# A change to a kernel

A Trainium2 kernel in Tile. Each change is traced through the code before it is run; then its result is given, and at the end why.

## The inputs

From the reference program:

~~~python
kernel_name = 'mk_perceiver_d1_seqx_r2_31ae89'
~~~

The reference program's inputs, by name, type and shape:

~~~text
x: float32 [16, 128, 512]
ctx_1024: float32 [16, 2048, 512]
L0_attn_Wq_down: float32 [512, 1024]
L0_attn_Wk_down: float32 [512, 1024]
L0_attn_Wv_down: float32 [512, 1024]
L0_attn_Wq_up_c: float32 [64, 16]
L0_attn_Wq_up_e: float32 [64, 16]
L0_attn_Wk_up_c: float32 [64, 16]
L0_attn_Wk_up_e: float32 [64, 16]
L0_attn_Wv_up: float32 [64, 32]
L0_attn_Wc: float32 [512, 512]
L0_ffn_Wr: float32 [8, 512]
L0_ffn_A: float32 [8, 64, 512]
L0_ffn_Bw: float32 [8, 512, 64]
~~~

## The kernel

This version passes the check below.

~~~python
import math
from contextlib import ExitStack
import numpy as np
import concourse.bass as bass
import concourse.tile as tile
from concourse import bacc, mybir
from concourse._compat import with_exitstack
from concourse.bass_utils import run_bass_kernel_spmd
F32 = mybir.dt.float32
F32R = mybir.dt.float32r
AF = mybir.ActivationFunctionType
ALU = mybir.AluOpType
AX = mybir.AxisListType
PSUM = bass.MemoryType.PSUM
DRAM = bass.MemoryType.DRAM
P = 128
B, S, V, D = 16, 128, 2048, 512
H, L, DH = 16, 64, 32
DE = DH // 2
E, R = 8, 64
KC = D // P
VC = V // 512
HC = H // 4
GB = 4
EPS = 1e-5
SCALE = 1.0 / math.sqrt(DH)
NEG = -1e30
C_ID, C_MASK, C_COS, C_SIN, C_RANK = 0, 128, 256, 272, 288
C_N = 296
POOL_T = (3, 7)
POOL_N = (3, 7)
AHEAD = 2
def constants():
    c = np.zeros((P, C_N), np.float32)
    c[:, C_ID : C_ID + P] = np.eye(P)
    c[:, C_MASK : C_MASK + P] = np.where(np.tril(np.ones((S, S), bool)), 0.0, NEG)
    inv = (1.0 / np.float32(10000.0) ** (np.arange(0, DE, 2, dtype=np.float32) / DE)).astype(np.float32)
    freqs = np.arange(S, dtype=np.float32)[:, None] * inv[None, :]
    emb = np.concatenate((freqs, freqs), axis=-1)
    c[:, C_COS : C_COS + DE] = np.cos(emb)
    c[:, C_SIN : C_SIN + DE] = np.sin(emb) * np.tile(np.array([-1.0, 1.0], np.float32), DE // 2)
    c[:, C_RANK : C_RANK + E] = np.arange(E, 0, -1)
    return c
class Split:
    def __init__(self, hi, lo):
        self.hi, self.lo = hi, lo
    def __getitem__(self, at):
        return Split(self.hi[at], self.lo[at])
    def flat(self, pattern):
        return Split(self.hi.rearrange(pattern), self.lo.rearrange(pattern))
@with_exitstack
def perceiver_block(ctx: ExitStack, tc: tile.TileContext, io: dict, out: bass.AP):
    nc = tc.nc
    const = ctx.enter_context(tc.tile_pool(name="const", bufs=1))
    sb = ctx.enter_context(tc.tile_pool(name="sb", bufs=1))
    ps = ctx.enter_context(tc.tile_pool(name="ps", bufs=1, space=PSUM))
    dram = ctx.enter_context(tc.tile_pool(name="dram", bufs=1, space=DRAM))
    BUFS = {
        "stage": 4, "ctx_hi": 5, "ctx_lo": 5, "sc": 2,
        "pT_hi": 2, "pT_lo": 2, "x": 2, "h": 1, "h1": 1, "hT_hi": 1, "hT_lo": 1, "hT1_hi": 1, "hT1_lo": 1, "x1": 3, "f2k": 2, "vv": 2,
        "qk": 1, "qT_hi": 1, "qT_lo": 1, "att": 3, "aT": 2,
    }
    def new(tag, shape, name, dt=F32):
        return sb.tile(shape, dt, tag=tag, name=name, bufs=BUFS.get(tag, 2))
    PBUFS = {
        "sc": 2, "trB": 1, "av": 1, "tr": 2, "acc": 2}
    def bank(tag, name):
        return ps.tile([P, 512], F32, tag=tag, name=name, bufs=PBUFS[tag])
    def new_split(tag, shape, name):
        return Split(
            new(f"{tag}_hi", shape, f"{name}_hi", F32R), new(f"{tag}_lo", shape, f"{name}_lo", F32R)
        )
    def split(dst, src, low=None):
        nc.scalar.copy(dst.hi, src)
        (low or nc.vector).tensor_tensor(dst.lo, src, dst.hi.bitcast(F32), ALU.subtract)
    def product(acc, a, b, start, stop):
        nc.tensor.matmul(acc, a.hi, b.hi, start=start, stop=False)
        nc.tensor.matmul(acc, a.hi, b.lo, start=False, stop=False)
        nc.tensor.matmul(acc, a.lo, b.hi, start=False, stop=stop)
    cst = const.tile([P, C_N], F32, name="cst")
    nc.sync.dma_start(cst, io["consts"])
    ident = cst[:, C_ID : C_ID + P]
    mask = cst[:, C_MASK : C_MASK + S]
    mhalf = const.tile([P, 1], F32, name="mhalf")
    nc.gpsimd.memset(mhalf, -0.5)
    kb = Split(
        const.tile([P, HC, 4, S], F32R, name="kb_hi"), const.tile([P, HC, 4, S], F32R, name="kb_lo")
    )
    nc.gpsimd.memset(kb.hi.bitcast(F32), 0.0)
    nc.gpsimd.memset(kb.lo.bitcast(F32), 0.0)
    spill = dram.tile([B, S, D], F32, name="spill")
    rest_of = dram.tile([B, S, D], F32, name="rest_of")
    w_r = const.tile([P, KC, E], F32, name="w_r")
    nc.gpsimd.dma_start(w_r, io["WrT"].rearrange("(c p) n -> p c n", p=P))
    def small(n, tag, name, parts=P):
        return new(tag, [parts, n], name)
    def layernorm(src, name, tag="h"):
        stats = small(6, "stats", f"st_{name}")
        nc.vector.bn_stats(stats, src)
        mv = small(2, "mv", f"mv_{name}")
        nc.vector.bn_aggr(mv, stats)
        rstd = small(1, "rstd", f"rs_{name}")
        nc.gpsimd.tensor_scalar_add(rstd, mv[:, 1:2], EPS)
        nc.gpsimd.tensor_tensor(rstd, rstd, mhalf, ALU.pow)
        h = new(tag, [P, D], f"h_{name}")
        nc.vector.tensor_scalar(h, src, mv[:, 0:1], rstd, ALU.subtract, ALU.mult)
        return h
    def turned(src, name, at=0, tag="tr"):
        tr = bank(tag, f"tr_{name}")
        for c in range(4):
            nc.tensor.transpose(
                tr[:, c * P : (c + 1) * P], src[:, at + c * P : at + (c + 1) * P], ident
            )
        return tr
    def blocks(tr):
        return tr.rearrange("p (c t) -> p c t", c=4)
    w = {}
    def load_weights():
        for n in "qkvc":
            w[n] = Split(
                const.tile([P, KC, D], F32R, name=f"w_{n}_hi", tag=f"w_{n}_hi", bufs=1),
                const.tile([P, KC, D], F32R, name=f"w_{n}_lo", tag=f"w_{n}_lo", bufs=1),
            ) if n != "c" else None
        ups = {}
        for n in "qkv":
            up = ups[n] = const.tile([P, 2 * DH], F32, name=f"up_{n}")
            nc.gpsimd.memset(up, 0.0)
            for j in range(2):
                rows, at = slice(j * L, (j + 1) * L), j * DH
                if n == "v":
                    nc.gpsimd.dma_start(up[rows, at : at + DH], io["Wv_up"])
                else:
                    nc.gpsimd.dma_start(up[rows, at : at + DE], io[f"W{n}_up_c"])
                    nc.gpsimd.dma_start(up[rows, at + DE : at + DH], io[f"W{n}_up_e"])
        for n in "qkv":
            down = []
            for g, part in enumerate(("hi", "lo")):
                t = const.tile([P, 4, D], F32, tag=f"w_c_{part}", name=f"down_{n}_{g}", bufs=1)
                nc.sync.dma_start(
                    t, io[f"W{n}_downT"][g * 512 : (g + 1) * 512].rearrange("(a p) c -> p a c", p=P)
                )
                down.append(t)
            yield
            for c in range(KC):
                fold = bank("acc", f"fold_{n}_{c}")
                for pair in range(H // 2):
                    nc.tensor.matmul(
                        fold[:, pair * 2 * DH : (pair + 1) * 2 * DH],
                        down[pair // 4][:, pair % 4, c * P : (c + 1) * P],
                        ups[n],
                        start=True,
                        stop=True,
                    )
                split(w[n][:, c, :], fold)
                yield
        w["c"] = Split(
            const.tile([P, KC, D], F32R, name="w_c_hi", tag="w_c_hi", bufs=1),
            const.tile([P, KC, D], F32R, name="w_c_lo", tag="w_c_lo", bufs=1),
        )
        for i in range(2):
            t = new("stage", [P, 2, D], f"wc_{i}")
            nc.sync.dma_start(t, io["Wc"].rearrange("(c p) n -> p c n", p=P)[:, 2 * i : 2 * i + 2])
            split(w["c"][:, 2 * i : 2 * i + 2, :], t)
        yield
    class Stream:
        def __init__(self, tag, source, pool_parts):
            self.tag, self.source, self.pool_parts = tag, source, pool_parts
            self.ready, self.n = {}, 0
        def get(self, k):
            while self.n < min(k + 1 + AHEAD, 2 * VC * B):
                i = self.n
                t = new("stage", [P, 2, 512], f"{self.tag}_st_{i}")
                nc.sync.dma_start(t, self.source(*divmod(i, 2 * VC)))
                s = new_split("ctx", [P, 2, 512], f"{self.tag}_{i}")
                split(s, t, nc.gpsimd if i % (2 * VC) in self.pool_parts else None)
                self.ready[i] = s
                self.n += 1
            return self.ready.pop(k)
    def source_T(b, i):
        v, half = divmod(i, 2)
        return io["ctxT"][b, half * 256 : (half + 1) * 256, v * 512 : (v + 1) * 512].rearrange(
            "(c p) n -> p c n", p=P
        )
    def source_N(b, i):
        return io["ctx"][b, i * 256 : (i + 1) * 256].rearrange("(j p) d -> p j d", p=P)
    stream_T = Stream("ctxT", source_T, POOL_T)
    stream_N = Stream("ctx", source_N, POOL_N)
    state, tokens, heads = {}, {}, {}
    def scores(b):
        x = new("x", [P, D], f"x_{b}")
        nc.sync.dma_start(x, io["x"][b])
        h = layernorm(x, f"1_{b}", "h1")
        yield
        hT = new_split("hT1", [P, KC, S], f"hT1_{b}")
        split(hT, blocks(turned(h, f"1_{b}", 0, "trB")))
        yield
        sc = []
        mx = small(VC, "mx", f"mx_{b}")
        for v in range(VC):
            acc = bank("sc", f"psc_{b}_{v}")
            if v % 2 == 0:
                sc.append(new("sc", [P, 1024], f"sc_{b}_{v}"))
            for half in range(2):
                ct = stream_T.get((b * VC + v) * 2 + half)
                for j in range(2):
                    c = 2 * half + j
                    product(acc, hT[:, c, :], ct[:, j, :], c == 0, c == KC - 1)
                if half == 1:
                    nc.vector.tensor_scalar(
                        sc[-1][:, v % 2 * 512 : (v % 2 + 1) * 512], acc, 1.0, None, ALU.mult, ALU.max,
                        accum_out=mx[:, v : v + 1],
                    )
                yield
        nm = small(1, "nm", f"nm_{b}")
        nc.vector.tensor_reduce(nm, mx, AX.X, ALU.max, negate=True)
        parts = small(2, "parts", f"parts_{b}")
        for i in range(2):
            nc.scalar.activation(sc[i], sc[i], AF.Exp, bias=nm, accum_out=parts[:, i : i + 1])
        den = small(1, "den", f"den_{b}")
        nc.gpsimd.tensor_tensor(den, parts[:, :1], parts[:, 1:], ALU.add)
        rden = small(1, "rden", f"rden_{b}")
        nc.vector.reciprocal(rden, den)
        state[b] = (sc, rden)
        yield
    def gather(b):
        sc, rden = state.pop(b)
        def turn(v):
            pT = new_split("pT", [P, 4, P], f"pT_{b}_{v}")
            split(pT, blocks(turned(sc[v // 2], f"p_{b}_{v}", v % 2 * 512, "trB")))
            return pT
        acc = bank("av", f"av_{b}")
        ahead = turn(0)
        yield
        for v in range(VC):
            now = ahead
            if v == VC - 1:
                x = new("x", [P, D], f"xx_{b}")
                nc.sync.dma_start(x, io["x"][b])
            for half in range(2):
                ct = stream_N.get((b * VC + v) * 2 + half)
                for j in range(2):
                    n = 2 * half + j
                    product(
                        acc, now[:, n, :], ct[:, j, :],
                        v == 0 and n == 0, v == VC - 1 and n == 3,
                    )
                if half == 0 and v + 1 < VC:
                    ahead = turn(v + 1)
                yield
        x1 = new("x1", [P, D], f"x1_{b}")
        nc.vector.scalar_tensor_tensor(x1, acc, rden, x, ALU.mult, ALU.add)
        tokens[b] = x1
        yield
    def project(b):
        x1 = tokens.pop(b)
        h = layernorm(x1, f"2_{b}")
        hT = new_split("hT", [P, KC, S], f"hT2_{b}")
        yield
        split(hT, blocks(turned(h, f"2_{b}")))
        yield
        qk = new("qk", [P, 2, D], f"qk_{b}")
        vv = new("vv", [P, D], f"vv_{b}")
        for i, n in enumerate("qkv"):
            acc = bank("acc", f"{n}_{b}")
            for c in range(KC):
                product(acc, hT[:, c, :], w[n][:, c, :], c == 0, c == KC - 1)
                if c == 1:
                    yield
            nc.scalar.copy(vv if n == "v" else qk[:, i, :], acc)
            if n == "k":
                e = qk.rearrange("p i (h f) -> p (i h) f", f=DH)[:, :, DE:]
                rot = new("f2k", [P, 2 * H, DE], f"rot_{b}")
                for odd in range(2):
                    nc.gpsimd.tensor_tensor(
                        rot[:, :, odd::2],
                        e[:, :, 1 - odd :: 2],
                        cst[:, None, C_SIN + odd : C_SIN + DE : 2].to_broadcast([P, 2 * H, DE // 2]),
                        ALU.mult,
                    )
                nc.vector.tensor_tensor(
                    e, e, cst[:, None, C_COS : C_COS + DE].to_broadcast([P, 2 * H, DE]), ALU.mult
                )
                nc.vector.tensor_tensor(e, e, rot, ALU.add)
            yield
        qT = new_split("qT", [P, HC, S], f"qT_{b}")
        split(qT, blocks(turned(qk[:, 0, :], f"q_{b}")))
        kT = blocks(turned(qk[:, 1, :], f"k_{b}"))
        for j in range(4):
            rows = slice(j * DH, (j + 1) * DH)
            split(kb[rows, :, j, :], kT[rows])
        heads[b] = (x1, qT, vv)
        yield
    def attend(b):
        x1, qT, vv = heads.pop(b)
        nmx = small(H, "nmx", f"nmx_{b}")
        sm = small(H, "sm", f"sm_{b}")
        rsm = small(H, "rsm", f"rsm_{b}")
        atts = []
        for c in range(HC):
            acc = bank("acc", f"pss_{b}_{c}")
            product(acc, qT[:, c, :], kb[:, c].flat("p h t -> p (h t)"), True, True)
            att = new("att", [P, 4, S], f"att_{b}_{c}")
            hs = slice(4 * c, 4 * c + 4)
            for i in range(4):
                nc.vector.tensor_tensor_reduce(
                    att[:, i, :], acc[:, i * S : (i + 1) * S], mask, 1.0, -3e38, ALU.add, ALU.max,
                    accum_out=nmx[:, 4 * c + i : 4 * c + i + 1],
                )
            nc.vector.tensor_scalar_mul(nmx[:, hs], nmx[:, hs], -SCALE)
            for i in range(4):
                at = 4 * c + i
                nc.scalar.activation(
                    att[:, i, :], att[:, i, :], AF.Exp,
                    bias=nmx[:, at : at + 1], scale=SCALE, accum_out=sm[:, at : at + 1],
                )
            nc.vector.reciprocal(rsm[:, hs], sm[:, hs])
            nc.gpsimd.tensor_tensor(
                att, att, rsm[:, hs, None].to_broadcast([P, 4, S]), ALU.mult
            )
            atts.append(att)
            yield
        acc = bank("acc", f"y_{b}")
        for c in range(HC):
            aT = new("aT", [P, 4, S], f"aT_{b}_{c}")
            nc.scalar.copy(
                aT, blocks(turned(atts[c].rearrange("p h t -> p (h t)"), f"a_{b}_{c}"))
            )
            for j in range(4):
                at = c * P + j * DH
                nc.tensor.matmul(
                    acc[j * DH : (j + 1) * DH, c * P : (c + 1) * P],
                    vv[:, at : at + DH], aT[:, j, :], start=True, stop=True,
                )
            yield
        yT = new_split("hT", [P, HC, S], f"yT_{b}")
        split(yT, blocks(acc))
        acc = bank("acc", f"o_{b}")
        yield
        for c in range(HC):
            product(acc, yT[:, c, :], w["c"][:, c, :], c == 0, c == HC - 1)
        x2 = new("f2k", [P, D], f"x2_{b}")
        nc.vector.tensor_tensor(x2, acc, x1, ALU.add)
        nc.gpsimd.dma_start(spill[b], x2)
        yield
    def load_experts():
        for n, key in (("a", "AT"), ("b", "BT")):
            w[n] = []
            for i in range(2):
                t = new("stage", [P, 2, D], f"w{n}_{i}")
                nc.sync.dma_start(t, io[key].rearrange("(c p) n -> p c n", p=P)[:, 2 * i : 2 * i + 2])
                s = new_split("ctx", [P, 2, D], f"w_{n}_{i}")
                split(s, t)
                w[n].append(s)
        yield
    def prepare(b0):
        shape = [P, KC, GB, S]
        n = "kq"[b0 // GB % 2]
        hT = Split(
            const.tile(shape, F32R, tag=f"w_{n}_hi", name=f"hT3_hi_{b0}", bufs=1),
            const.tile(shape, F32R, tag=f"w_{n}_lo", name=f"hT3_lo_{b0}", bufs=1),
        )
        first = small(KC * GB, "first", f"first_{b0}")
        for g in range(GB):
            x2 = new("x", [P, D], f"x3_{b0}_{g}")
            nc.sync.dma_start(x2, spill[b0 + g])
            h = layernorm(x2, f"3_{b0}_{g}", "h1")
            r = new("hT1_hi", [P, D], f"res_{b0}_{g}")
            nc.gpsimd.tensor_tensor(r, x2, h, ALU.add)
            nc.sync.dma_start(rest_of[b0 + g], r)
            split(hT[:, :, g, :], blocks(turned(h, f"3_{b0}_{g}", 0, "trB")))
            yield
        first = first.rearrange("p (c g) -> p c g", c=KC)
        nc.gpsimd.tensor_tensor(
            first, hT.hi[:, :, :, 0].bitcast(F32), hT.lo[:, :, :, 0].bitcast(F32), ALU.add
        )
        lg = bank("av", f"lg_{b0}")
        for c in range(KC):
            nc.tensor.matmul(
                lg[:GB, :E], first[:, c, :], w_r[:, c, :], start=(c == 0), stop=(c == KC - 1)
            )
        def tiny(n, tag):
            return sb.tile([GB, n], F32, tag=f"g_{tag}", name=f"g_{tag}_{b0}", bufs=1)
        rank = cst[:GB, C_RANK : C_RANK + E]
        z = tiny(E, "z")
        nc.vector.tensor_copy(z, lg[:GB, :E])
        top, best = [], []
        for n in range(2):
            m, key, k, one = tiny(1, f"m{n}"), tiny(E, f"key{n}"), tiny(1, f"k{n}"), tiny(E, f"one{n}")
            nc.vector.tensor_reduce(m, z, AX.X, ALU.max)
            nc.vector.scalar_tensor_tensor(key, z, m, rank, ALU.is_equal, ALU.mult)
            nc.vector.tensor_reduce(k, key, AX.X, ALU.max)
            nc.vector.tensor_scalar(one, rank, k, None, ALU.is_equal)
            top.append(m)
            best.append(one)
            if n == 0:
                rest = tiny(E, "rest")
                nc.vector.scalar_tensor_tensor(rest, one, -3e38, z, ALU.mult, ALU.add)
                z = rest
        nm, ex, dn = tiny(1, "nm"), tiny(1, "ex"), tiny(1, "dn")
        nc.vector.tensor_scalar_mul(nm, top[0], -1.0)
        nc.scalar.activation(ex, top[1], AF.Exp, bias=nm)
        nc.vector.tensor_scalar_add(dn, ex, 1.0)
        nc.vector.reciprocal(dn, dn)
        gate = tiny(E, "gate")
        nc.vector.scalar_tensor_tensor(gate, best[1], ex, best[0], ALU.mult, ALU.add)
        wide = new("hT1_lo", [GB, E, R], f"wide_{b0}")
        nc.vector.tensor_scalar(wide, gate[:, :, None].to_broadcast([GB, E, R]), dn, None, ALU.mult)
        yield
        gp = bank("av", f"gp_{b0}")
        for m in range(KC):
            nc.tensor.matmul(
                gp[:, m * GB : (m + 1) * GB],
                wide.rearrange("b e r -> b (e r)")[:, m * P : (m + 1) * P],
                ident[:GB, :GB],
                start=True,
                stop=True,
            )
        gT = small(KC * GB, "gT", f"gT_{b0}")
        nc.vector.tensor_copy(gT, gp[:, : KC * GB])
        group[b0] = (hT, gT)
        yield
    def experts(b0):
        hT, gT = group.pop(b0)
        mid = []
        for m in range(KC):
            if m % 2 == 0:
                pair = Split(
                    new("stage", [P, 2, GB, S], f"mid_hi_{b0}_{m}", F32R),
                    new("stage", [P, 2, GB, S], f"mid_lo_{b0}_{m}", F32R),
                )
            acc = bank("sc", f"mid_{b0}_{m}")
            for c in range(KC):
                product(
                    acc,
                    w["a"][c // 2][:, c % 2, m * P : (m + 1) * P],
                    hT[:, c].flat("p g t -> p (g t)"),
                    c == 0,
                    c == KC - 1,
                )
            gated = new("pT_lo", [P, GB, S], f"gated_{b0}_{m}")
            nc.vector.tensor_tensor(
                gated,
                acc.rearrange("p (g t) -> p g t", g=GB),
                gT[:, m * GB : (m + 1) * GB, None].to_broadcast([P, GB, S]),
                ALU.mult,
            )
            split(pair[:, m % 2], gated)
            mid.append(pair[:, m % 2])
            yield
        for g in range(GB):
            acc = bank("sc", f"ffn_{b0}_{g}")
            for m in range(KC):
                product(acc, mid[m][:, g, :], w["b"][m // 2][:, m % 2, :], m == 0, m == KC - 1)
            res = new("pT_hi", [P, D], f"back_{b0}_{g}")
            nc.sync.dma_start(res, rest_of[b0 + g])
            o = new("vv", [P, D], f"out_{b0}_{g}")
            nc.vector.tensor_tensor(o, acc, res, ALU.add)
            nc.gpsimd.dma_start(out[b0 + g], o)
            yield
    def run(jobs):
        steps = []
        for n, (g, count, start, end) in enumerate(jobs):
            steps += [(start + (k + 0.5) / count * (end - start), n, g) for k in range(count)]
            steps.append((end, n, g))
        for _, _, g in sorted(steps, key=lambda s: s[:2]):
            next(g, None)
        for g, *_ in jobs:
            for _ in g:
                raise AssertionError("a job has more steps than it said")
    group = {}
    folding = load_weights()
    jobs = [(folding, 16, 0.0, 1.6)]
    for b in range(B):
        jobs += [
            (scores(b), 11, b - 0.25, b + 1.0),
            (gather(b), 10, b + 1.1, b + 2.15),
            (project(b), 9, b + 2.25, b + 3.0),
            (attend(b), 10, b + 3.1, b + 4.0),
        ]
    t = B + 1.2
    jobs.append((load_experts(), 1, t, t))
    for n in range(B // GB):
        jobs.append((prepare(n * GB), 7, t, t + 0.4))
        t = max(t + 0.4, B + 1.5)
        jobs.append((experts(n * GB), 9, t, t + 0.5))
        t += 0.1 if n + 2 < B // GB else 1.0
    run(jobs)
def kernel(**inputs):
    def laid(a):
        return np.ascontiguousarray(a)
    p = {k.removeprefix("L0_attn_").removeprefix("L0_ffn_"): np.asarray(v) for k, v in inputs.items()}
    arrays = {
        "x": laid(p["x"]),
        "ctx": laid(p["ctx_1024"]),
        "ctxT": laid(p["ctx_1024"].transpose(0, 2, 1)),
        "Wq_downT": laid(p["Wq_down"].T),
        "Wk_downT": laid(p["Wk_down"].T),
        "Wv_downT": laid(p["Wv_down"].T),
        "Wq_up_c": laid(p["Wq_up_c"]),
        "Wq_up_e": laid(p["Wq_up_e"]),
        "Wk_up_c": laid(p["Wk_up_c"]),
        "Wk_up_e": laid(p["Wk_up_e"]),
        "Wv_up": laid(p["Wv_up"]),
        "Wc": laid(p["Wc"]),
        "WrT": laid(p["Wr"].T),
        "AT": laid(p["A"].reshape(E * R, D).T),
        "BT": laid(p["Bw"].transpose(0, 2, 1).reshape(E * R, D)),
        "consts": constants(),
    }
    nc = bacc.Bacc("TRN2", target_bir_lowering=False, num_devices=1)
    io = {
        n: nc.dram_tensor(f"in_{n}_dram", a.shape, F32, kind="ExternalInput").ap()
        for n, a in arrays.items()
    }
    out = nc.dram_tensor("out_0_dram", (B, S, D), F32, kind="ExternalOutput").ap()
    with tile.TileContext(nc, schedule_with_timeline_sim=True) as tc:
        perceiver_block(tc, io, out)
    r = run_bass_kernel_spmd(nc, [{f"in_{n}_dram": a for n, a in arrays.items()}], core_ids=[0])
    return r.results[0]["out_0_dram"]
~~~

## The check

Each version is built for the chip and then run in the instruction-level simulator with its race detector on. The run must end, and the outputs must be finite and agree with the reference within bounds. A version can fail by a data race, a semaphore race, a deadlock, NaN or inf, wrong values, a read of memory that it has not written, or a refusal by the build. The simulator fills memory that was never written with NaN and refuses most reads of bytes that still belong to an earlier tile. Tile gives a tile its slot at its first write; tiles of one tag take their slots in the order in which the code first writes them, while other ready work may be reordered; a deadlock over slots is found when the kernel is built. The race detector takes semaphore waits and drains, with what follows from them, as order. Queue order serves between TensorE's matmuls and transposes, except in the row-tile case below; on another engine it does not order a compute instruction's write after an earlier compute instruction's read, whatever the distance. It also counts as data races, when nothing orders them, two engines on one PSUM bank and 32-partition quadrant, reads included; two matmuls from different row tiles of one tiling mode into one bank and quadrant; and two Pool instructions in which different Q7 cores both read or both write the same 16 partitions, the cores being counted from each operand's start partition. A wait on an engine's compute instruction covers its earlier compute instructions. Most reads of SBUF or PSUM bytes last written under another tensor's name are refused, padding included.

## Change 1, to the kernel above

~~~diff
--- before.py
+++ after.py
@@ -56,6 +56,7 @@
     ps = ctx.enter_context(tc.tile_pool(name="ps", bufs=1, space=PSUM))
     dram = ctx.enter_context(tc.tile_pool(name="dram", bufs=1, space=DRAM))
     BUFS = {
+        "yT_hi": 1, "yT_lo": 1,
         "stage": 4, "ctx_hi": 5, "ctx_lo": 5, "sc": 2,
         "pT_hi": 2, "pT_lo": 2, "x": 2, "h": 1, "h1": 1, "hT_hi": 1, "hT_lo": 1, "hT1_hi": 1, "hT1_lo": 1, "x1": 3, "f2k": 2, "vv": 2,
         "qk": 1, "qT_hi": 1, "qT_lo": 1, "att": 3, "aT": 2,
@@ -63,6 +64,7 @@
     def new(tag, shape, name, dt=F32):
         return sb.tile(shape, dt, tag=tag, name=name, bufs=BUFS.get(tag, 2))
     PBUFS = {
+        "yT_hi": 1, "yT_lo": 1,
         "sc": 2, "trB": 1, "av": 1, "tr": 2, "acc": 2}
     def bank(tag, name):
         return ps.tile([P, 512], F32, tag=tag, name=name, bufs=PBUFS[tag])
@@ -86,12 +88,9 @@
     kb = Split(
         const.tile([P, HC, 4, S], F32R, name="kb_hi"), const.tile([P, HC, 4, S], F32R, name="kb_lo")
     )
-    nc.gpsimd.memset(kb.hi.bitcast(F32), 0.0)
-    nc.gpsimd.memset(kb.lo.bitcast(F32), 0.0)
     spill = dram.tile([B, S, D], F32, name="spill")
     rest_of = dram.tile([B, S, D], F32, name="rest_of")
     w_r = const.tile([P, KC, E], F32, name="w_r")
-    nc.gpsimd.dma_start(w_r, io["WrT"].rearrange("(c p) n -> p c n", p=P))
     def small(n, tag, name, parts=P):
         return new(tag, [parts, n], name)
     def layernorm(src, name, tag="h"):
@@ -116,6 +115,8 @@
         return tr.rearrange("p (c t) -> p c t", c=4)
     w = {}
     def load_weights():
+        nc.gpsimd.memset(kb.hi.bitcast(F32), 0.0)
+        nc.gpsimd.memset(kb.lo.bitcast(F32), 0.0)
         for n in "qkvc":
             w[n] = Split(
                 const.tile([P, KC, D], F32R, name=f"w_{n}_hi", tag=f"w_{n}_hi", bufs=1),
@@ -128,10 +129,10 @@
             for j in range(2):
                 rows, at = slice(j * L, (j + 1) * L), j * DH
                 if n == "v":
-                    nc.gpsimd.dma_start(up[rows, at : at + DH], io["Wv_up"])
+                    nc.sync.dma_start(up[rows, at : at + DH], io["Wv_up"])
                 else:
-                    nc.gpsimd.dma_start(up[rows, at : at + DE], io[f"W{n}_up_c"])
-                    nc.gpsimd.dma_start(up[rows, at + DE : at + DH], io[f"W{n}_up_e"])
+                    nc.sync.dma_start(up[rows, at : at + DE], io[f"W{n}_up_c"])
+                    nc.sync.dma_start(up[rows, at + DE : at + DH], io[f"W{n}_up_e"])
         for n in "qkv":
             down = []
             for g, part in enumerate(("hi", "lo")):
@@ -332,7 +333,7 @@
                     vv[:, at : at + DH], aT[:, j, :], start=True, stop=True,
                 )
             yield
-        yT = new_split("hT", [P, HC, S], f"yT_{b}")
+        yT = new_split("yT", [P, HC, S], f"yT_{b}")
         split(yT, blocks(acc))
         acc = bank("acc", f"o_{b}")
         yield
@@ -343,6 +344,7 @@
         nc.gpsimd.dma_start(spill[b], x2)
         yield
     def load_experts():
+        nc.sync.dma_start(w_r, io["WrT"].rearrange("(c p) n -> p c n", p=P))
         for n, key in (("a", "AT"), ("b", "BT")):
             w[n] = []
             for i in range(2):
@@ -353,12 +355,18 @@
                 w[n].append(s)
         yield
     def prepare(b0):
-        shape = [P, KC, GB, S]
-        n = "kq"[b0 // GB % 2]
-        hT = Split(
-            const.tile(shape, F32R, tag=f"w_{n}_hi", name=f"hT3_hi_{b0}", bufs=1),
-            const.tile(shape, F32R, tag=f"w_{n}_lo", name=f"hT3_lo_{b0}", bufs=1),
-        )
+        shape = [P, 2, GB, S]
+        hT = []
+        for i in range(2):
+            if b0 // GB % 2:
+                hi, lo = (
+                    const.tile(shape, F32R, tag=f"w_{'qk'[i]}_{n}", name=f"hT3_{n}_{b0}_{i}", bufs=1)
+                    for n in ("hi", "lo")
+                )
+            else:
+                hi = new(("sc", "ctx_hi")[i], shape, f"hT3_hi_{b0}_{i}", F32R)
+                lo = new(("sc", "ctx_lo")[i], shape, f"hT3_lo_{b0}_{i}", F32R)
+            hT.append(Split(hi, lo))
         first = small(KC * GB, "first", f"first_{b0}")
         for g in range(GB):
             x2 = new("x", [P, D], f"x3_{b0}_{g}")
@@ -367,12 +375,18 @@
             r = new("hT1_hi", [P, D], f"res_{b0}_{g}")
             nc.gpsimd.tensor_tensor(r, x2, h, ALU.add)
             nc.sync.dma_start(rest_of[b0 + g], r)
-            split(hT[:, :, g, :], blocks(turned(h, f"3_{b0}_{g}", 0, "trB")))
+            tr = blocks(turned(h, f"3_{b0}_{g}", 0, "trB"))
+            for i in range(2):
+                split(hT[i][:, :, g, :], tr[:, 2 * i : 2 * i + 2])
             yield
         first = first.rearrange("p (c g) -> p c g", c=KC)
-        nc.gpsimd.tensor_tensor(
-            first, hT.hi[:, :, :, 0].bitcast(F32), hT.lo[:, :, :, 0].bitcast(F32), ALU.add
-        )
+        for i in range(2):
+            nc.gpsimd.tensor_tensor(
+                first[:, 2 * i : 2 * i + 2],
+                hT[i].hi[:, :, :, 0].bitcast(F32),
+                hT[i].lo[:, :, :, 0].bitcast(F32),
+                ALU.add,
+            )
         lg = bank("av", f"lg_{b0}")
         for c in range(KC):
             nc.tensor.matmul(
@@ -433,7 +447,7 @@
                 product(
                     acc,
                     w["a"][c // 2][:, c % 2, m * P : (m + 1) * P],
-                    hT[:, c].flat("p g t -> p (g t)"),
+                    hT[c // 2][:, c % 2].flat("p g t -> p (g t)"),
                     c == 0,
                     c == KC - 1,
                 )
@@ -469,21 +483,26 @@
                 raise AssertionError("a job has more steps than it said")
     group = {}
     folding = load_weights()
-    jobs = [(folding, 16, 0.0, 1.6)]
+    jobs = [(folding, 16, -0.1, 0.9)]
+    first = [
+        ((-0.6, 0.5), (0.5, 1.1), (1.1, 1.6), (1.6, 2.2)),
+        ((0.6, 1.5), (1.5, 2.2), (2.25, 2.9), (2.9, 3.6)),
+        ((1.4, 2.4), (2.5, 3.4), (3.5, 4.2), (4.25, 5.0)),
+    ]
     for b in range(B):
-        jobs += [
-            (scores(b), 11, b - 0.25, b + 1.0),
-            (gather(b), 10, b + 1.1, b + 2.15),
-            (project(b), 9, b + 2.25, b + 3.0),
-            (attend(b), 10, b + 3.1, b + 4.0),
-        ]
-    t = B + 1.2
-    jobs.append((load_experts(), 1, t, t))
-    for n in range(B // GB):
-        jobs.append((prepare(n * GB), 7, t, t + 0.4))
-        t = max(t + 0.4, B + 1.5)
-        jobs.append((experts(n * GB), 9, t, t + 0.5))
-        t += 0.1 if n + 2 < B // GB else 1.0
+        o = b - 0.6
+        times = ((o - 0.25, o + 1.0), (o + 1.1, o + 2.15), (o + 2.25, o + 3.0), (o + 3.1, o + 4.0))
+        if b < len(first):
+            times = first[b]
+        for job, count, when in zip((scores, gather, project, attend), (11, 10, 9, 10), times):
+            jobs.append((job(b), count, *when))
+    t = B - 0.6
+    jobs.append((load_experts(), 1, t + 0.9, t + 0.9))
+    for n, (p0, p1, e0, e1) in enumerate(
+        ((1.16, 1.4, 1.4, 1.9), (1.5, 1.9, 1.9, 2.4), (2.0, 2.4, 2.4, 2.9), (3.05, 3.3, 3.3, 3.9))
+    ):
+        jobs.append((prepare(n * GB), 7, t + p0, t + p1))
+        jobs.append((experts(n * GB), 9, t + e0, t + e1))
     run(jobs)
 def kernel(**inputs):
     def laid(a):
~~~

### Trace

1. Diff in order.
- `BUFS` and `PBUFS` gain `yT_hi`, `yT_lo`; no bank is asked for under those tags.
- The `kb` memsets move into `load_weights`; the `up` loads go from gpsimd to sync.
- `w_r` is loaded in `load_experts`, on sync.
- `yT` leaves the `hT` tags.
- `prepare` makes two half tiles `[P,2,GB,S]`: even groups in `sc`, `sc`, `ctx_hi`, `ctx_lo`; odd groups in `w_q_*`, `w_k_*`. Its splits, `first` and the experts' `hT` index follow.
- The times of every job change.

2. Space: the growth is 2 x 2048 bytes per partition, so a total is needed.
- `const`: cst 1184, mhalf 32, kb 16384, w_r 128, eight weight halves 65536, ups 768. Sum 84032.
- `sb` large: stage 16384, ctx 40960, sc 8192, pT 8192, x 4096, h and h1 4096, hT 4096, hT1 4096, x1 6144, f2k 4096, vv 4096, qk 4096, qT 4096, att 6144, aT 4096. Sum 122880.
- Small tags: eight of 64 is 512, five of 128 is 640, fourteen `g_` of 32 is 448. Sum 1600.
- Before: 208512. After: 212608. The Trainium skill's SBUF page gives about 208 KiB usable, which is 212992. That leaves at most a few hundred bytes. The new half tiles are 2*4*128*4 = 4096 bytes: equal to an `sc` or `ctx` slot, half of a `w_q` slot. It fits, narrowly.

3. Moved first writes. `load_weights` takes its first step at -0.1 + 0.5/16 = -0.07. The kb memsets there precede `project(0)`, which starts at 1.1 and writes only diagonal blocks; `attend` reads the full rows afterwards. `w_r` is loaded at 15.4+0.9 = 16.3; its first reader is the `lg` matmul of `prepare(0)`, which starts at 16.56. The `up` rows still get memset, then DMA, then the fold; the overlap on one tile is a tracked dependency. All bytes are written under the name that is read.

4. Python order of the early jobs. Does any `pop` precede its assignment? `scores(0)` sets `state` at 0.45, `gather(0)` pops at 0.53. `scores(1)` sets at 1.459, `gather(1)` starts at 1.535. `gather(2)` ends by 3.4, `project(2)` starts after 3.5. `project(1)` sets `heads` at 2.864, `attend(1)` starts after 2.9. Folding ends by 0.9, ahead of `project(0)`. For b >= 3 all four jobs shift by -0.6 together. Counts 11, 10, 9, 10 match the yields. No missing key.

5. Stream slots, five per `ctx` half. Each stream keeps up to two tiles ahead. While T has k, k+1, k+2, N keeps two: five. At `gather(0)` N loads 0, 1, 2 while T holds 8, 9: five. Does order between batches hold? `scores(1)` makes its last get at 1.377 and `scores(2)` its first at 1.627; `scores(2)` last at 2.26, `scores(3)` first at 2.434. The gathers 0.5–1.1, 1.5–2.2, 2.5–3.4, 3.5– do not overlap.

6. SBUF `sc`, two slots. `sc_3_0` is first written at 2.548, yet `gather(2)` reads `sc_2_0` in `turn(1)` at 2.635, later in the code. Can this close a cycle? `turn(1)` needs `trB`, a `pT` slot and `sc_2_0`; the older `pT` tiles were consumed by `gather(1)`. It needs nothing behind `sc_3_0`, so it may be scheduled ahead. `scores(3)` needs a third `psc` bank only at its step 6, 2.889. The wait resolves. `sc_3_2` at 3.002 follows `turn(3)` at 2.995.

7. The end of the streams. `gather(15)` runs 15.5–16.55. `load_experts` at 16.3 falls after its step 7 (16.2875), whose get(126) has already first-written tile 127. Tile 127 plus four expert tiles are five `ctx` slots, and 126's products are already issued. Tile 127 is consumed at 16.39, without needing the experts. `prepare(0)` at 16.56 takes the fifth `ctx` slot and both `sc` slots; the last `sc_15` read was `turn(3)` at step 5. Four stage tiles are released by their splits.

8. Odd group in `w_q`, `w_k`. `prepare(4)` runs 16.9–17.3 and its first split is at 16.929. `project(15)` runs 16.65–17.4 and still reads `w["q"]` at 16.942 and `w["k"]` at 17.025 and 17.108. Overwrite or cycle? The slot is granted only when all accessors of the old tile, these included, are done, so no bytes are lost. For a cycle, `project(15)` must need something held by the blocked `prepare(4)`. What that holds or queues: `x`, `h1`, `hT1_hi`, `trB`, layernorm smalls, and behind its splits `first`, `av`, the `g_` tiles, `hT1_lo` and `gT`. `project(15)` uses `h`, `hT`, `acc`, `tr`, `qk`, `vv`, `f2k`, `qT`, and its own smalls are written at 16.69, earlier. No edge returns, so the wait ends.

9. `vv`, two slots. `out_0_*` are written from 17.05 to 17.22 while `vv_14` may be held; the other slot was freed with `attend(13)` at 16.4 and cycles through the output DMAs. `vv_15` follows at 17.275. `out_4_*` at about 17.55 use the slot beside `vv_15`. Progress remains.

10. Reuse between groups. `experts(0)` ends at 17.3; `prepare(8)` starts at 17.4 in the same `sc` and `ctx` slots. `experts(4)` ends at 17.8; `prepare(12)` starts at 18.45 in `w_q`, `w_k`. `attend(15)` spills by 18.4, before `prepare(12)` reads `spill[15]`. The four stage tiles of one group's `mid` are released before the next group.

11. `acc`, two banks. `y_2` is written from 4.5875, `q_3` at 4.858, and `o_2` at 4.9625 after `yT` has read `y_2` at 4.8875. `yT` now has its own slot, so it no longer waits on `project`'s `hT`.

12. Operands and values. `tr[:, 2*i:2*i+2]` is `[P,2,128]`, matching `hT[i][:, :, g, :]`. `first[:, 2*i:2*i+2]` and `hT[i].hi[:, :, :, 0]` are both `[P,2,4]`, in SBUF on Pool. PSUM is still read by ScalarE and VectorE only. `hT[c // 2][:, c % 2]` maps c=0..3 to the chunks the splits wrote. The generator's `n` is its own; `i` is consumed at unpacking.

13. Forecast. The riskiest access is the write of `hT3` into `w_q`/`w_k` ahead of `project(15)`'s last reads; the release over all accessors together with the disjoint tags of step 8 closes it. The thinnest margin is the few hundred bytes of step 2. No fault was found, so the version is expected to pass.

Verdict before the run: it passes the check (chance of passing: 86 in 100).

### Result

The version passed the check.

## Why change 1 passed

A near version deadlocked:

~~~text
DeadlockException: Deadlock detected!
Tile tr_3_0_1_7890 (needed by I-7891, InstMatmult from kernel.py::110) is waiting for a slot of tag 'trB' of pool 'ps' (bufs=1); all of that tag's slots are held by tr_3_0_0_7867.
Tile hT3_hi_0_1_7850 (needed by I-7874, InstTensorCopy from kernel.py::76) is waiting for a slot of tag 'sc' of pool 'sb' (bufs=2); all of that tag's slots are held by hT3_hi_0_0_7848, hT3_lo_0_0_7849.
Tile x3_4_0_8118 (needed by I-8119, InstDMACopy from kernel.py::373) is waiting for a slot of tag 'x' of pool 'sb' (bufs=2); all of that tag's slots are held by x3_0_2_7915, x3_0_3_7938.
[cut]
~~~

From that version to this one:

~~~diff
--- before.py
+++ after.py
@@ -365,5 +365,5 @@
                 )
             else:
-                hi = new("sc", shape, f"hT3_hi_{b0}_{i}", F32R)
+                hi = new(("sc", "ctx_hi")[i], shape, f"hT3_hi_{b0}_{i}", F32R)
                 lo = new(("sc", "ctx_lo")[i], shape, f"hT3_lo_{b0}_{i}", F32R)
             hT.append(Split(hi, lo))
~~~

`prepare(0)` needs four half tiles alive together. The message's rule is that a tile waits while all slots of its tag are held, and `sc` has `bufs=2`. In the near version, `new("sc", ...)` gave `hi` the tag `sc` for both `i`, and `lo` takes `("sc", "ctx_lo")[i]`. Three tiles therefore wanted two slots: the message shows `hT3_hi_0_1_7850`, wanted by I-7874, waiting on `hT3_hi_0_0_7848` and `hT3_lo_0_0_7849`.

Those two are read by `experts(0)`, whose products also read `hT[1]`, so neither can be released before the blocked tile is written. The bank `tr_3_0_0_7867`, whose second half is still unread, then holds the only `trB` slot and stops `tr_3_0_1_7890`. The wait on `x` is likely downstream of this.

Now `(("sc", "ctx_hi")[i]` puts the second `hi` tile in `ctx_hi`: two tiles in two `sc` slots, one each in `ctx_hi` and `ctx_lo`. Those have five slots; the four expert tiles of `load_experts` keep four, and the fifth is free once context tile 127 is consumed. The last `sc_15` read is `turn(3)`, so both `sc` slots come free too. Odd groups use `w_q_*` and `w_k_*`, one tile per tag.

On a chip. No chip run of this version is shown, and a pass in the simulator leaves that open.

The trace in hindsight. The forecast was right. Step 7 decided it: tile 127 plus four expert tiles fill the five `ctx` slots, and `prepare(0)` then takes "the fifth `ctx` slot and both `sc` slots", and it is the `sc` part of that count that the near version exceeded. One detail of step 7 is false: tile 127 is first written by get(125) at `gather(15)`'s step 6, where `min(k + 1 + AHEAD, 2 * VC * B)` already reaches 128, and get(126) loads nothing; the order that step 7 concludes still holds. Step 13 named the `w_q`/`w_k` overwrite as the riskiest access instead; the pass settles that wait, as it settles the narrow margin of step 2 at build.

To carry over. When a large tile is split into halves that borrow slots of existing tags, count per tag how many are alive together until the last reader, adding long-lived tiles of that tag such as the expert weights, and compare with `bufs`.
